# A change to a kernel

A Trainium2 kernel in raw Bass. Each change is traced through the code before it is run; then its result is given, and at the end why.

## The inputs

From the reference program:

~~~python
kernel_name = 'mk_seq_preln_d1_jaxref_r8_3b8beb'
~~~

The reference program's inputs, by name, type and shape:

~~~text
L0_attn_x: float32 [2, 1024, 512]
L0_attn_wq: float32 [4096, 512]
L0_attn_wk: float32 [1024, 512]
L0_attn_wv: float32 [1024, 512]
L0_attn_wo: float32 [512, 4096]
L0_ffn_gate_q: int32 [1792, 512]
L0_ffn_gate_absmax: float32 [14336]
L0_ffn_up_q: int32 [1792, 512]
L0_ffn_up_absmax: float32 [14336]
L0_ffn_down_q: int32 [512, 1792]
L0_ffn_down_absmax: float32 [14336]
~~~

## The kernel

This version passes the check below. Parts that the changes do not touch are left out, as marked.

~~~python
from contextlib import ExitStack
import concourse.bass as bass
import concourse.mybir as mybir
import numpy as np
F32 = mybir.dt.float32
F32R = mybir.dt.float32r
I32 = mybir.dt.int32
ALU = mybir.AluOpType
ACT = mybir.ActivationFunctionType
AX = mybir.AxisListType
P = 128
BATCH, SEQ, D = 2, 1024, 512
N_KV, GROUP, HD, WINDOW = 8, 4, 128, 64
M_FFN, QBLOCK = 1792, 64
EPS = 1e-5
SCALE = float(HD) ** -0.5
MASKED = -1.0e30
KC = D // P
STEP = 512
TILES = BATCH * SEQ // P
SEQ_TILES = SEQ // P
ITS = BATCH * N_KV
STEPS = 2 * ITS
BLOCKS = STEP // QBLOCK
BANKS = BLOCKS // 2
MT = M_FFN // P
PAIRS = MT // 2
CH = 256
NF_CHUNKS = 3 * D // CH
NF_PER_STEP = NF_CHUNKS // 2
NF_ITS = MT
V_AT, K_AT, Q_AT = 0, KC * HD, 2 * KC * HD
QKV_COLS = Q_AT + KC * GROUP * HD
WO_COLS = GROUP * D
NF_LINES = [
# ... lines 36 to 44 left out
def times(i, c, per, off):
    const = c * per + off
    assert const >= 0
    return const if i is None else i * (2 * per) + const
def of_pair(i, p, per, off):
    return per * p + off if i is None else i * per + (per * p + off)
def build(nc, x, w_qkv, w_o, codes, absmax, out):
    ctx = ExitStack()
    with ctx:
        w_ffn = nc.dram_tensor("w_ffn_dram", (MT, P, 3 * D), F32).ap()
        sems = {}
        def sem(name):
            if name not in sems:
                sems[name] = ctx.enter_context(nc.semaphore(name))
            return sems[name]
        def sb(stack, name, shape, dt=F32):
            return stack.enter_context(nc.sbuf_tensor(name, shape, dt))
        resid = sb(ctx, "resid", [P, TILES, D])
        ident = sb(ctx, "ident", [P, P])
        stats = sb(ctx, "stats", [P, TILES, 6])
        meanvar = sb(ctx, "meanvar", [P, TILES, 2])
# ... lines 66 to 72 left out
            nf_q = sb(nf4, "nf_q", [P, 2, CH], I32)
            nf_am = sb(nf4, "nf_am", [P, 2, CH])
            nf_line = sb(nf4, "nf_line", [P, 2, 8, CH])
        wf_hi = sb(ctx, "wf_hi", [P, 2, 3, D], F32R)
        wf_lo = sb(ctx, "wf_lo", [P, 2, 3, D], F32R)
        with ExitStack() as att:
            xnT_hi = sb(att, "xnT_hi", [P, KC, SEQ], F32R)
            xnT_lo = sb(att, "xnT_lo", [P, KC, SEQ], F32R)
            qkv_hi = sb(att, "qkv_hi", [P, QKV_COLS], F32R)
            qkv_lo = sb(att, "qkv_lo", [P, QKV_COLS], F32R)
            wo_hi = sb(att, "wo_hi", [P, GROUP, D], F32R)
            wo_lo = sb(att, "wo_lo", [P, GROUP, D], F32R)
            qT = sb(att, "qT", [P, GROUP // 2, BLOCKS, 2, QBLOCK])
            kT = sb(att, "kT", [P, 2, WINDOW + STEP])
            vT = sb(att, "vT", [P, 2, WINDOW + STEP])
            vwin_hi = sb(att, "vwin_hi", [P, BLOCKS, HD], F32R)
            vwin_lo = sb(att, "vwin_lo", [P, BLOCKS, HD], F32R)
            masked_s = sb(att, "masked_s", [P, 2, 4, P])
            probs = sb(att, "probs", [P, 2, 4, P])
            pT_hi = sb(att, "pT_hi", [P, 2, 2, 2 * P], F32R)
            pT_lo = sb(att, "pT_lo", [P, 2, 2, 2 * P], F32R)
            oT_hi = sb(att, "oT_hi", [P, GROUP, STEP], F32R)
            oT_lo = sb(att, "oT_lo", [P, GROUP, STEP], F32R)
            mask = sb(att, "mask", [P, 2, P])
            rowmax = sb(att, "rowmax", [P, 2, 4])
            negmax = sb(att, "negmax", [P, 2, 4])
            rowsum = sb(att, "rowsum", [P, 2, 4])
            rsum = sb(att, "rsum", [P, 2, 4])
        with ExitStack() as ffn:
            x2T = [[sb(ffn, f"x2T{b}_{part}", [P, KC, SEQ], F32R) for part in ("hi", "lo")]
                   for b in range(BATCH)]
            hT_hi = sb(ffn, "hT_hi", [P, 2, TILES * P], F32R)
            hT_lo = sb(ffn, "hT_lo", [P, 2, TILES * P], F32R)
            silu_g = sb(ffn, "silu_g", [P, 2, STEP])
            h_full = sb(ffn, "h_full", [P, 2, STEP])
        def bank_pair(name):
            return [ctx.enter_context(nc.psum_tensor(f"{name}{k}", [P, STEP], F32)) for k in range(2)]
        ps_r, ps_s, ps_p, ps_o = (bank_pair(n) for n in ("ps_r", "ps_s", "ps_p", "ps_o"))
        def o_slot(oT, j):
            return oT[:, :, 2 * QBLOCK * j:2 * QBLOCK * (j + 1)].rearrange("p h (b q) -> p b h q", b=2)
        def o_psum(j):
            return ps_o[j % 2][:].rearrange("p (b h q) -> p b h q", b=2, h=GROUP)
        block = ctx.enter_context(nc.Block())
        @block.sync
        def _(sp):
            def load_x(t0, t1):
                sp.dma_start(resid[:, t0:t1, :],
                             x[P * t0:P * t1, :].rearrange("(t p) d -> p t d", p=P)
                             ).then_inc(sem(f"x_loaded{t0}"), 16)
            def load_qkv(i, it, g):
                sp.wait_ge(sem("wo_split"), times(i, 2 * it, 2, 0))
                sp.dma_start(w_raw[:], w_qkv[g]).then_inc(sem("raw_loaded"), 16)
            def load_wo(i, it, g):
                sp.wait_ge(sem("qkv_split"), times(i, 2 * it, 3, 6))
                sp.dma_start(w_raw[:, 0:WO_COLS], w_o[g]).then_inc(sem("raw_loaded"), 16)
            def nf_place(i, it, m):
                col = m * CH
                return (bass.ds(it if i is None else i + it, 1), slice(col, col + CH))
            def nf_load(i, it, m):
                tile, cols = nf_place(i, it, m)
                if i is not None or it or m >= 2:
                    sp.wait_ge(sem("nf_lines_done"), times(i, 2 * it, NF_PER_STEP, m - 1))
                    sp.wait_ge(sem("nf_dequantised"), times(i, 2 * it, NF_PER_STEP, m - 1))
                loaded = sem(f"nf_loaded{m % 2}")
                sp.dma_start(nf_q[:, m % 2, :], codes[tile, :, cols].rearrange("o p c -> (o p) c")
                             ).then_inc(loaded, 16)
                for half in range(2):
                    sp.dma_start(nf_am[64 * half:64 * half + 64, m % 2, :],
                                 absmax[tile, half, cols].broadcast_to([64, CH])).then_inc(loaded, 16)
            def nf_store(i, it, m):
                tile, cols = nf_place(i, it, m)
                sp.wait_ge(sem("nf_dequantised"), times(i, 2 * it, NF_PER_STEP, m + 1))
                sp.dma_start(w_ffn[tile, :, cols].rearrange("o p c -> (o p) c"),
                             nf_line[:, m % 2, 0, :]).then_inc(sem(f"nf_stored{m % 2}"), 16)
            def iteration(i, it, g, next_g, nf):
                if nf:
                    nf_load(i, it, 0)
                    if i is not None or it:
                        nf_store(i, it - 1, NF_CHUNKS - 1)
                load_wo(i, it, g)
                for m in range(1, NF_CHUNKS) if nf else ():
                    nf_load(i, it, m)
                    if m == NF_CHUNKS - 1 and next_g is not None:
                        load_qkv(i, it + 1, next_g)
                    nf_store(i, it, m - 1)
                if not nf and next_g is not None:
                    load_qkv(i, it + 1, next_g)
            for t in range(4):
# ... lines 161 to 164 left out
            load_x(8, 16)
            iteration(None, 0, 0, 1, True)
            with sp.Fori(0, N_KV - 2) as i:
                iteration(i, 1, group(i, 1), group(i, 2), True)
            iteration(None, N_KV - 1, N_KV - 1, 0, True)
            with sp.Fori(0, NF_ITS - N_KV) as i:
                iteration(i, N_KV, group(i, 0), group(i, 1), True)
            nf_store(None, NF_ITS - 1, NF_CHUNKS - 1)
            iteration(None, NF_ITS, NF_ITS - N_KV, NF_ITS - N_KV + 1, False)
# ... lines 174 to 188 left out
        def _(pool):
            pool.memset(ident[:], 0.0).then_inc(sem("ident_zero"), 1)
            pool.wait_ge(sem("ident_zero"), 1)
            pool.affine_select(out=ident[:], in_=ident[:], compare_op=ALU.not_equal, fill=1.0, base=0,
                               pattern=[[-1, P]], channel_multiplier=1).then_inc(sem("ident_ready"), 1)
            pool.memset(mask[:], 0.0).then_inc(sem("mask_zero"), 1)
# ... lines 195 to 211 left out
            def waits_end():
                pool.sem_inc(sem("pool_waits"), 1)
            def split_qkv(i, it, at, to):
                last = QKV_COLS // 512
                if i is None and it == 0:
                    pool.wait_ge(sem("raw_loaded" if at else "first_vk_loaded"), 16)
                elif at == 0:
                    pool.wait_ge(sem("raw_loaded"), times(i, 2 * it, 16, 16))
                    if i is not None or it > 0:
                        pool.wait_ge(sem("proj_ready"), times(i, 2 * it, 6, 0))
                for k in range(at, to):
                    cols = slice(512 * k, 512 * k + 512)
                    if k == at:
                        waits_end()
                    pool.tensor_scalar(qkv_hi[:, cols], w_raw[:, cols], 1.0, 0.0, ALU.mult, ALU.add
                                       ).then_inc(sem("qkv_rounded"), 1)
                    pool.wait_ge(sem("qkv_rounded"), times(i, 2 * it, last // 2, k + 1))
                    pool.tensor_tensor(qkv_lo[:, cols], w_raw[:, cols], qkv_hi[:, cols].bitcast(F32),
                                       ALU.subtract).then_inc(sem("qkv_split"), 1)
            def split_wo(i, it):
                pool.wait_ge(sem("raw_loaded"), times(i, 2 * it, 16, 32))
                if i is not None or it > 0:
                    pool.wait_ge(sem("out_ready"), times(i, 2 * it, 4, 0))
                waits_end()
                for k in range(GROUP):
                    raw = w_raw[:, D * k:D * k + D]
                    pool.tensor_scalar(wo_hi[:, k, :], raw, 1.0, 0.0, ALU.mult, ALU.add
                                       ).then_inc(sem("wo_rounded"), 1)
                    pool.wait_ge(sem("wo_rounded"), times(i, 2 * it, GROUP // 2, k + 1))
                    pool.tensor_tensor(wo_lo[:, k, :], raw, wo_hi[:, k, :].bitcast(F32),
                                       ALU.subtract).then_inc(sem("wo_split"), 1)
            def nf_lines(i, it, m):
                q = nf_q[:, m % 2, :]
                pool.wait_ge(sem(f"nf_loaded{m % 2}"), times(i, 2 * it, 72, 48 * (m // 2 + 1)))
                if i is not None or it or m >= 2:
                    pool.wait_ge(sem(f"nf_stored{m % 2}"), times(i, 2 * it, 24, 16 * (m // 2)))
                waits_end()
                L = [nf_line[:, m % 2, j, :] for j in range(8)]
                pool.tensor_scalar(L[3], q, 1.0, -7.0, ALU.mult, ALU.add).then_inc(sem("nf_shifted"), 1)
                pool.tensor_scalar(L[7], q, 1.0, -8.0, ALU.mult, ALU.add).then_inc(sem("nf_shifted"), 1)
                pool.wait_ge(sem("nf_shifted"), times(i, 2 * it, NF_CHUNKS, 2 * (m + 1)))
                waits_end()
                for j in (0, 1, 2, 4, 5, 6):
                    shift, slope, intercept = NF_LINES[j]
                    last = pool.tensor_scalar(L[j], {0: q, 7: L[3], 8: L[7]}[shift], slope, intercept,
                                              ALU.mult, ALU.add)
                last.then_inc(sem("nf_six_lines"), 1)
                pool.wait_ge(sem("nf_six_lines"), times(i, 2 * it, NF_PER_STEP, m + 1))
                waits_end()
                for j in (3, 7):
                    _, slope, intercept = NF_LINES[j]
                    last = pool.tensor_scalar(L[j], L[j], slope, intercept, ALU.mult, ALU.add)
                last.then_inc(sem("nf_lines_done"), 1)
            def normalise(i, c, j):
                pool.wait_ge(sem("rsum_ready"), times(i, c, 4, j + 1))
                p = probs[:, j % 2]
                pool.tensor_tensor(p, p, rsum[:, j % 2, :, None].broadcast_to([P, 4, P]),
                                   ALU.mult).then_inc(sem("normalised"), 1)
            def iteration(i, it, nf, next_nf, last=False):
                c = 2 * it
                for m in range(1, NF_PER_STEP) if nf else ():
                    nf_lines(i, it, m)
                for j in range(BANKS):
                    normalise(i, c, j)
                if nf:
                    nf_lines(i, it, NF_PER_STEP)
                split_wo(i, it)
                for m in range(NF_PER_STEP + 1, NF_CHUNKS) if nf else ():
                    nf_lines(i, it, m)
                if not last:
                    split_qkv(i, it + 1, 0, 2)
                for j in range(BANKS):
                    normalise(i, c + 1, j)
                    if not last:
                        split_qkv(i, it + 1, j + 2, j + 3)
                if next_nf:
                    nf_lines(i, it + 1, 0)
            split_qkv(None, 0, 0, 2)
            split_qkv(None, 0, 2, QKV_COLS // 512)
            nf_lines(None, 0, 0)
            iteration(None, 0, True, True)
            with pool.Fori(0, NF_ITS - 2) as i:
                iteration(i, 1, True, True)
            iteration(None, NF_ITS - 1, True, False)
            iteration(None, NF_ITS, False, False)
            iteration(None, NF_ITS + 1, False, False, last=True)
            def split_wf(i, off, kinds, name):
                n = 2 * len(kinds)
                waits_end()
                for a, (t, m) in enumerate((t, m) for t in range(2) for m in kinds):
                    raw = wf_raw[:, t, m, :]
                    pool.tensor_scalar(wf_hi[:, t, m, :], raw, 1.0, 0.0, ALU.mult, ALU.add
                                       ).then_inc(sem(name + "_rounded"), 1)
                    pool.wait_ge(sem(name + "_rounded"), (off * n + a + 1) if i is None else i * n + (off * n + a + 1))
                    pool.tensor_tensor(wf_lo[:, t, m, :], raw, wf_hi[:, t, m, :].bitcast(F32),
                                       ALU.subtract).then_inc(sem(name + "_split"), 1)
            def wf_down(i, off):
                split_wf(i, off, (2,), "down")
            def round_h(i, off):
                for n in range(8):
                    tb, t = n // 2, n % 2
                    pool.wait_ge(sem("h_ready"), (8 * off + n + 1) if i is None else i * 8 + (8 * off + n + 1))
                    waits_end()
                    pool.tensor_scalar(hT_hi[:, t, STEP * tb:STEP * tb + STEP], h_full[:, t, :],
                                       1.0, None, ALU.mult).then_inc(sem("h_rounded"), 1)
# ... lines 317 to 328 left out
        def _(act):
            def copy(out_, in_):
                return act.activation(out_, in_, ACT.Copy)
            def stds(t0, t1, n):
                act.wait_ge(sem("var_ready"), n)
                act.wait_ge(sem("eps_ready"), 1)
                act.activation(std[:, t0:t1], meanvar[:, t0:t1, 1], ACT.Sqrt, bias=eps[:, 0:1]
                               ).then_inc(sem("std_ready"), 1)
            def norm_hi(n, hi, ps, at):
                act.wait_ge(sem("xnT_ready"), n + 1)
                copy(hi[:, :, at * P:at * P + P],
                     ps[n % 2][:].rearrange("p (k t) -> p k t", k=KC)).then_inc(sem("xnT_rounded"), 1)
            def norm1_hi(t):
                norm_hi(t, xnT_hi, ps_s, t % SEQ_TILES)
            def norm2_hi(t):
                norm_hi(TILES + t, x2T[t // SEQ_TILES][0], ps_s if t < 4 else ps_r, t % SEQ_TILES)
            def step(i, c, first=False, extra={}):
                u = c % 2
                def point(name):
                    for f, t in extra.get(name, ()):
                        f(t)
                act.wait_ge(sem("proj_ready"), times(i, c, 6, 1))
                if not first:
                    act.wait_ge(sem("vwin_ready"), times(i, c, 2, 0))
                else:
                    act.wait_ge(sem("pad_zero"), 1)
                ps = ps_r[0]
                if u == 0:
                    copy(vT[:, 1, 0:WINDOW], ps[:, STEP - WINDOW:STEP])
                copy(vT[:, u, WINDOW:], ps[:]).then_inc(sem("v_copied"), 1)
                act.wait_ge(sem("proj_ready"), times(i, c, 6, 2))
                if not first:
                    act.wait_ge(sem("score_ready"), times(i, c, 4, 0))
                ps = ps_r[1]
                if u == 0:
                    copy(kT[:, 1, 0:WINDOW], ps[:, STEP - WINDOW:STEP])
                copy(kT[:, u, WINDOW:], ps[:]).then_inc(sem("qk_copied"), 1)
                point("keys")
                for h in range(GROUP):
                    act.wait_ge(sem("proj_ready"), times(i, c, 6, 3 + h))
                    copy(qT[:, h // 2, :, h % 2, :], ps_r[h % 2][:].rearrange(
                        "p (b q) -> p b q", b=BLOCKS)).then_inc(sem("qk_copied"), 1)
                    k = h
                    if k >= 2:
                        continue
                    act.wait_ge(sem("vwin_ready"), times(i, c, 2, k + 1))
                    if not first:
                        act.wait_ge(sem("pv_ready"), times(i, c, 4, 0))
                    copy(vwin_hi[:, 4 * k:4 * k + 4, :], ps_p[k][:].rearrange("p (w d) -> p w d", w=4)
                         ).then_inc(sem("vwin_rounded"), 1)
                    point(f"query{h}")
                def exps(j):
                    act.wait_ge(sem("negmax_ready"), times(i, c, 4, j + 1))
                    if not first or j >= 2:
                        act.wait_ge(sem("pT_ready"), times(i, c, 4, j - 1))
                    for t in range(4):
                        last = act.activation(probs[:, j % 2, t, :], masked_s[:, j % 2, t, :], ACT.Exp,
                                              bias=negmax[:, j % 2, t:t + 1], scale=SCALE,
                                              accum_out=rowsum[:, j % 2, t:t + 1])
                    last.then_inc(sem("exp_done"), 1)
                def pT(j):
                    act.wait_ge(sem("pT_ready"), times(i, c, 4, j + 1))
                    if not first or j >= 2:
                        act.wait_ge(sem("pv_ready"), times(i, c, 4, j - 1))
                    copy(pT_hi[:, j % 2], ps_p[j % 2][:].rearrange("p (b q) -> p b q", b=2)
                         ).then_inc(sem("pT_rounded"), 1)
                def oT(j):
                    act.wait_ge(sem("pv_ready"), times(i, c, 4, j + 1))
                    if not first:
                        act.wait_ge(sem("out_ready"), times(i, c - 1, 4, j + 1))
                    copy(o_slot(oT_hi, j), o_psum(j)).then_inc(sem("oT_rounded"), 1)
                exps(0)
                exps(1)
                pT(0)
                exps(2)
                pT(1)
                exps(3)
                oT(0)
                pT(2)
                oT(1)
                point("out3")
                pT(3)
                oT(2)
                point("values2")
                oT(3)
                point("values3")
            def boundary(t):
                return {"out3": [(norm1_hi, t)], "values2": [(norm1_hi, t + 1)],
                        "values3": [(norm1_hi, t + 2), (norm1_hi, t + 3)]}, second_half(t)
            def second_half(t):
                return {"keys": [(norm1_hi, t + 4), (norm1_hi, t + 5)],
                        "query0": [(norm1_hi, t + 6), (norm1_hi, t + 7)]}
            stds(0, 4, 4)
            for t in range(4):
                norm1_hi(t)
            stds(4, SEQ_TILES, SEQ_TILES)
            step(None, 0, True, second_half(0))
            step(None, 1)
            with act.Fori(0, N_KV - 2) as i:
                step(i, 2)
                step(i, 3)
            step(None, 2 * N_KV - 2)
            stds(SEQ_TILES, TILES, TILES)
            before, after = boundary(SEQ_TILES)
            step(None, 2 * N_KV - 1, extra=before)
            step(None, 2 * N_KV, extra=after)
            step(None, 2 * N_KV + 1)
            with act.Fori(0, NF_ITS - N_KV - 1) as i:
                step(i, 2 * N_KV + 2)
                step(i, 2 * N_KV + 3)
# ... lines 439 to 441 left out
            step(None, STEPS - 2)
            step(None, STEPS - 1, extra={"values2": [(norm2_hi, 0)], "values3": [(norm2_hi, 1)]})
            stds(SEQ_TILES, SEQ_TILES + 4, TILES + SEQ_TILES + 4)
            norm2_hi(2)
            norm2_hi(3)
            def silu(i, p, n):
                act.wait_ge(sem("gate_ready"), of_pair(i, p, 8, n + 1))
                if n >= 2:
                    act.wait_ge(sem("h_ready"), of_pair(i, p, 8, n - 1))
                act.activation(silu_g[:, n % 2, :], ps_s[n % 2][:], ACT.Silu
                               ).then_inc(sem("silu_ready"), 1)
            for tb in range(4):
# ... lines 454 to 461 left out
                if tb < 3:
                    norm2_hi(t + 2)
                    norm2_hi(t + 3)
            with act.Fori(0, PAIRS - 1) as i:
                for n in range(8):
                    silu(i, 1, n)
        @block.vector
        def _(dve):
            def variances(t, n):
                dve.bn_stats(stats[:, t, :], resid[:, t, :]).then_inc(sem("stats_ready"), 1)
                dve.wait_ge(sem("stats_ready"), n + 1)
                dve.bn_aggr(meanvar[:, t, :], stats[:, t, :]).then_inc(sem("var_ready"), 1)
            def rstds(t0, t1, n):
                dve.wait_ge(sem("std_ready"), n)
                dve.reciprocal(rstd[:, t0:t1], std[:, t0:t1]).then_inc(sem("rstd_ready"), 1)
            def normalise(t, n, r):
                dve.wait_ge(sem("rstd_ready"), r)
                if n >= 2:
                    dve.wait_ge(sem("xnT_ready"), n - 1)
                dve.tensor_scalar(xn[:, n % 2, :], resid[:, t, :], meanvar[:, t, 0:1], rstd[:, t:t + 1],
                                  ALU.subtract, ALU.mult).then_inc(sem("xn_ready"), 1)
            def norm_lo(n, lo, hi, ps, at):
                dve.wait_ge(sem("xnT_rounded"), n + 1)
                cols = slice(at * P, at * P + P)
                dve.tensor_tensor(lo[:, :, cols], ps[n % 2][:].rearrange("p (k t) -> p k t", k=KC),
                                  hi[:, :, cols].bitcast(F32), ALU.subtract
                                  ).then_inc(sem("xnT_split"), 1)
            def normalise1(t):
                normalise(t, t, min(t // 4, 2) + 1)
            def norm1_lo(t):
                norm_lo(t, xnT_lo, xnT_hi, ps_s, t % SEQ_TILES)
            def normalise2(t):
                normalise(t, TILES + t, 3 + max(t // 4, 1))
            def norm2_lo(t):
                hi, lo = x2T[t // SEQ_TILES]
                norm_lo(TILES + t, lo, hi, ps_s if t < 4 else ps_r, t % SEQ_TILES)
            def rest(lo, ps, hi):
                return dve.tensor_tensor(lo, ps, hi.bitcast(F32), ALU.subtract)
            def nf_least(i, it, m):
                L = [nf_line[:, m % 2, j, :] for j in range(8)]
                dve.wait_ge(sem("nf_lines_done"), times(i, 2 * it, NF_PER_STEP, m + 1))
                dve.scalar_tensor_tensor(L[0], L[0], 0.0, L[1], ALU.min, ALU.min)
                dve.tensor_tensor(L[2], L[2], L[3], ALU.min)
                dve.scalar_tensor_tensor(L[4], L[4], 0.0, L[5], ALU.max, ALU.max)
                dve.tensor_tensor(L[6], L[6], L[7], ALU.max).then_inc(sem("nf_quarters"), 1)
            def nf_combine(i, it, m):
                L = [nf_line[:, m % 2, j, :] for j in range(8)]
                dve.wait_ge(sem("nf_quarters"), times(i, 2 * it, NF_PER_STEP, m + 1))
                dve.tensor_tensor(L[1], L[0], L[2], ALU.min)
                dve.tensor_tensor(L[5], L[4], L[6], ALU.max).then_inc(sem("nf_halves"), 1)
                dve.wait_ge(sem("nf_halves"), times(i, 2 * it, NF_PER_STEP, m + 1))
                dve.tensor_tensor(L[3], L[1], L[5], ALU.add).then_inc(sem("nf_coded"), 1)
                dve.wait_ge(sem("nf_coded"), times(i, 2 * it, NF_PER_STEP, m + 1))
                dve.tensor_tensor(L[0], L[3], nf_am[:, m % 2, :], ALU.mult
                                  ).then_inc(sem("nf_dequantised"), 1)
            def step(i, c, nf, first=False, extra={}):
                u = c % 2
                def point(name):
                    for f, t in extra.get(name, ()):
                        f(t)
                def vwin(k):
                    dve.wait_ge(sem("vwin_rounded"), times(i, c, 2, k + 1))
                    w = slice(4 * k, 4 * k + 4)
                    rest(vwin_lo[:, w, :], ps_p[k][:].rearrange("p (w d) -> p w d", w=4),
                         vwin_hi[:, w, :]).then_inc(sem("vwin_split"), 1)
                def softmax(j):
                    dve.wait_ge(sem("score_ready"), times(i, c, 4, j + 1))
                    if not first or j >= 2:
                        dve.wait_ge(sem("exp_done"), times(i, c, 4, j - 1))
                    m = mask[:, 0:2] if u == 0 and j == 0 else mask[:, 1:2].broadcast_to([P, 2, P])
                    s = masked_s[:, j % 2]
                    dve.tensor_tensor(s.rearrange("p (b g) k -> p b g k", b=2),
                                      ps_s[j % 2][:].rearrange("p (b g k) -> p b g k", b=2, g=2),
                                      m[:, :, None, :].broadcast_to([P, 2, 2, P]),
                                      ALU.add).then_inc(sem("masked"), 1)
                    dve.wait_ge(sem("masked"), times(i, c, 4, j + 1))
                    dve.tensor_reduce(rowmax[:, j % 2, :], s, AX.X, ALU.max).then_inc(sem("max_ready"), 1)
                    dve.wait_ge(sem("max_ready"), times(i, c, 4, j + 1))
                    dve.tensor_scalar(negmax[:, j % 2, :], rowmax[:, j % 2, :], -SCALE, None, ALU.mult
                                      ).then_inc(sem("negmax_ready"), 1)
                def recip(j):
                    dve.wait_ge(sem("exp_done"), times(i, c, 4, j + 1))
                    if not first or j >= 2:
                        dve.wait_ge(sem("normalised"), times(i, c, 4, j - 1))
                    dve.reciprocal(rsum[:, j % 2, :], rowsum[:, j % 2, :]).then_inc(sem("rsum_ready"), 1)
                def pT(j):
                    dve.wait_ge(sem("pT_rounded"), times(i, c, 4, j + 1))
                    rest(pT_lo[:, j % 2], ps_p[j % 2][:].rearrange("p (b q) -> p b q", b=2), pT_hi[:, j % 2]
                         ).then_inc(sem("pT_split"), 1)
                def oT(j):
                    dve.wait_ge(sem("oT_rounded"), times(i, c, 4, j + 1))
                    rest(o_slot(oT_lo, j), o_psum(j), o_slot(oT_hi, j)).then_inc(sem("oT_split"), 1)
                def add_out(k):
                    if not first:
                        residual(i, c, k)
                def nf_parts(*parts):
                    for k in parts if nf else ():
                        (nf_combine if k % 2 else nf_least)(i, c // 2, u * NF_PER_STEP + k // 2)
                point("start")
                nf_parts(*(() if first else (0, 1)))
                vwin(0)
                vwin(1)
                nf_parts(*((0, 1) if first else (2, 3, 4)))
                softmax(0)
                softmax(1)
                add_out(0)
                recip(0)
                softmax(2)
                recip(1)
                softmax(3)
                add_out(1)
                pT(0)
                nf_parts(*((2, 3) if first else (5,)))
                recip(2)
                pT(1)
                add_out(2)
                recip(3)
                oT(0)
                pT(2)
                oT(1)
                add_out(3)
                point("out3")
                pT(3)
                oT(2)
                point("values2")
                oT(3)
                nf_parts(*((4, 5) if first else ()))
                point("values3")
            def residual(i, c, k):
                dve.wait_ge(sem("out_ready"), times(i, c - 1, 4, k + 1))
                u = (c - 1) % 2
                seq = 0 if c - 1 < STEPS // 2 else SEQ_TILES
                r = resid[:, seq + 4 * u + k, :]
                dve.tensor_tensor(r, ps_r[k % 2][:], r, ALU.add).then_inc(sem("out_added"), 1)
            def variances_of(t0, t1, before):
                return [(lambda t: variances(t, before + t), t) for t in range(t0, t1)]
            def second_half(t):
                return {"start": [(norm1_lo, t + 4), (norm1_lo, t + 5), (normalise1, t + 6),
                                  (normalise1, t + 7), (norm1_lo, t + 6), (norm1_lo, t + 7)]}
            dve.memset(eps[:], EPS).then_inc(sem("eps_ready"), 1)
            for t in range(4):
                dve.wait_ge(sem(f"x_loaded{t}"), 16)
                variances(t, t)
            rstds(0, 4, 1)
            for t in range(4):
                normalise1(t)
                if t:
                    norm1_lo(t - 1)
            norm1_lo(3)
            dve.wait_ge(sem("x_loaded4"), 16)
            for t in range(4, SEQ_TILES):
                variances(t, t)
            rstds(4, SEQ_TILES, 2)
            normalise1(4)
            normalise1(5)
            step(None, 0, True, True, second_half(0))
            dve.wait_ge(sem("x_loaded8"), 16)
            step(None, 1, True, extra={"start": variances_of(8, 10, 0), "out3": variances_of(10, 12, 0)})
            with dve.Fori(0, N_KV - 2) as i:
                step(i, 2, True)
                step(i, 3, True)
            step(None, 2 * N_KV - 2, True,
                 extra={"start": variances_of(12, 14, 0), "out3": variances_of(14, 16, 0)})
            rstds(SEQ_TILES, TILES, 3)
            t = SEQ_TILES
            step(None, 2 * N_KV - 1, True, extra={
                "start": [(normalise1, t), (normalise1, t + 1)],
                "out3": [(norm1_lo, t), (normalise1, t + 2)],
                "values2": [(norm1_lo, t + 1), (normalise1, t + 3)],
                "values3": [(norm1_lo, t + 2), (norm1_lo, t + 3), (normalise1, t + 4), (normalise1, t + 5)]})
            step(None, 2 * N_KV, True, extra=second_half(t))
            step(None, 2 * N_KV + 1, True)
            with dve.Fori(0, NF_ITS - N_KV - 1) as i:
                step(i, 2 * N_KV + 2, True)
                step(i, 2 * N_KV + 3, True)
            dve.wait_ge(sem("out_added"), 4 * STEPS // 2)
            step(None, 2 * NF_ITS, False, extra={"start": variances_of(0, 4, TILES)})
            step(None, 2 * NF_ITS + 1, False, extra={"start": variances_of(4, 8, TILES)})
            step(None, STEPS - 2, False)
            rstds(0, SEQ_TILES, 4)
            step(None, STEPS - 1, False, extra={
                "start": [(normalise2, 0), (normalise2, 1)],
                "values2": [(norm2_lo, 0), (normalise2, 2)],
                "values3": [(norm2_lo, 1), (normalise2, 3)]})
            def second_variances(t0, count):
                dve.wait_ge(sem("out_added"), count)
                for t in range(t0, t0 + 4):
                    variances(t, TILES + t)
# ... lines 650 to 660 left out
            def inner(i, p, n):
                dve.wait_ge(sem("up_ready"), of_pair(i, p, 8, n + 1))
                dve.wait_ge(sem("silu_ready"), of_pair(i, p, 8, n + 1))
                if n >= 2:
                    dve.wait_ge(sem("h_split"), of_pair(i, p, 8, n - 1))
                dve.tensor_tensor(h_full[:, n % 2, :], ps_p[n % 2][:], silu_g[:, n % 2, :], ALU.mult
                                  ).then_inc(sem("h_ready"), 1)
            def inner_lo(i, p, n):
                cols = slice(STEP * (n // 2), STEP * (n // 2) + STEP)
                dve.wait_ge(sem("h_rounded"), of_pair(i, p, 8, n + 1))
                dve.tensor_tensor(hT_lo[:, n % 2, cols], h_full[:, n % 2, :],
                                  hT_hi[:, n % 2, cols].bitcast(F32), ALU.subtract
                                  ).then_inc(sem("h_split"), 1)
            def down(i, p, t0, t1):
                for t in range(t0, t1):
                    dve.wait_ge(sem("down_ready"), of_pair(i, p, TILES, t + 1))
                    r = resid[:, t, :]
                    dve.tensor_tensor(r, ps_o[t % 2][:], r, ALU.add).then_inc(sem("down_added"), 1)
# ... lines 679 to 710 left out
        def _(pe):
            def product(ps, parts):
                n = 3 * len(parts)
                a = 0
                for (s_hi, s_lo), (m_hi, m_lo) in parts:
                    for s, m in ((s_hi, m_hi), (s_hi, m_lo), (s_lo, m_hi)):
                        last = pe.matmul(ps, s, m, start=(a == 0), stop=(a == n - 1))
                        a += 1
                return last
            def transposes(n, ps):
                pe.wait_ge(sem("xn_ready"), n + 1)
                if n >= 2:
                    pe.wait_ge(sem("xnT_split"), n - 1)
                for k in range(KC):
                    last = pe.transpose(ps[n % 2][:, k * P:k * P + P], xn[:, n % 2, k * P:k * P + P], ident[:])
                last.then_inc(sem("xnT_ready"), 1)
            def tile1(t):
                if t in (SEQ_TILES, SEQ_TILES + 1):
                    pe.wait_ge(sem("masked"), 4 * STEPS // 2 - 1 + t % 2)
                transposes(t, ps_s)
            def tile2(t):
                if t < 2:
                    pe.wait_ge(sem("masked"), 4 * STEPS - 1 + t)
                transposes(TILES + t, ps_s if t < 4 else ps_r)
            def project(i, c, at, width, cols, bank):
                toks = slice(STEP * (c % 2), STEP * (c % 2) + STEP)
                def part(w, k):
                    a = at + k * width + cols
                    return w[:, a:a + HD]
                product(ps_r[bank][:], [
                    ((part(qkv_hi, k), part(qkv_lo, k)), (xnT_hi[:, k, toks], xnT_lo[:, k, toks]))
                    for k in range(KC)]).then_inc(sem("proj_ready"), 1)
            def values_of(i, c):
                if c % 2 == 0:
                    pe.wait_ge(sem("qkv_split"), times(i, c, 3, 1))
                if i is not None or c >= 2:
                    pe.wait_ge(sem("out_added"), times(i, c - 2, 4, 3))
                project(i, c, V_AT, HD, 0, 0)
            def keys_of(i, c):
                if i is not None or c >= 2:
                    pe.wait_ge(sem("out_added"), times(i, c - 2, 4, 4))
                if c % 2 == 0:
                    pe.wait_ge(sem("qkv_split"), times(i, c, 3, 2))
                project(i, c, K_AT, HD, 0, 1)
            def step(i, c, first=False, ahead=True, extra={}):
                u = c % 2
                def point(name):
                    for f, t in extra.get(name, ()):
                        f(t)
                def windows(k):
                    if not first:
                        pe.wait_ge(sem("pT_split"), times(i, c, 4, k - 1))
                    for w in range(4):
                        b = 4 * k + w
                        last = pe.transpose(ps_p[k][:, w * HD:w * HD + HD],
                                            vT[:, u, QBLOCK * b:QBLOCK * b + 2 * WINDOW], ident[:])
                    last.then_inc(sem("vwin_ready"), 1)
                point("keys")
                for h in range(GROUP):
                    if h == 0:
                        pe.wait_ge(sem("v_copied"), times(i, c, 1, 1))
                        if u == 0:
                            pe.wait_ge(sem("qkv_split"), times(i, c, 3, 6))
                    else:
                        pe.wait_ge(sem("qk_copied"), times(i, c, 5, h))
                    project(i, c, Q_AT, GROUP * HD, h * HD, h % 2)
                    if h < 2:
                        windows(h)
                        point(f"query{h}")
                def scores(j, g):
                    if g == 0 and (not first or j >= 2):
                        pe.wait_ge(sem("masked"), times(i, c, 4, j - 1))
                    if g == 0 and j < 2 and i is None and c % (2 * N_KV) == 0:
                        pe.wait_ge(sem("xnT_split"), SEQ_TILES * (c // (2 * N_KV) + 1))
                    for b in range(2):
                        keys = slice(QBLOCK * (2 * j + b), QBLOCK * (2 * j + b) + 2 * WINDOW)
                        at = (2 * b + g) * P
                        last = pe.matmul(ps_s[j % 2][:, at:at + P],
                                         qT[:, g, 2 * j + b].rearrange("p h q -> p (h q)"),
                                         kT[:, u, keys], start=True, stop=True)
                    if g == 1:
                        last.then_inc(sem("score_ready"), 1)
                def probs_T(j):
                    pe.wait_ge(sem("normalised"), times(i, c, 4, j + 1))
                    if j >= 2:
                        pe.wait_ge(sem("pT_split"), times(i, c, 4, j - 1))
                    else:
                        pe.wait_ge(sem("vwin_split"), times(i, c, 2, j + 1))
                    for t in range(4):
                        last = pe.transpose(ps_p[j % 2][:, t * P:t * P + P], probs[:, j % 2, t, :], ident[:])
                    last.then_inc(sem("pT_ready"), 1)
                def values(j):
                    pe.wait_ge(sem("pT_split"), times(i, c, 4, j + 1))
                    pe.wait_ge(sem("vwin_split"), times(i, c, 2, j // 2 + 1))
                    if not first or j >= 2:
                        pe.wait_ge(sem("oT_split"), times(i, c, 4, j - 1))
                    for b in range(2):
                        last = product(ps_o[j % 2][:, b * 2 * P:(b + 1) * 2 * P], [
                            ((vwin_hi[:, 2 * j + b, :], vwin_lo[:, 2 * j + b, :]),
                             (pT_hi[:, j % 2, b, :], pT_lo[:, j % 2, b, :]))])
                    last.then_inc(sem("pv_ready"), 1)
                def out_tile(k):
                    if not first:
                        outputs(i, c, k)
                pe.wait_ge(sem("qk_copied"), times(i, c, 5, 3))
                scores(0, 0)
                scores(1, 0)
                pe.wait_ge(sem("qk_copied"), times(i, c, 5, 5))
# ... lines 819 to 825 left out
                out_tile(1)
                if first:
                    values_of(i, c + 1)
                    keys_of(i, c + 1)
# ... lines 830 to 835 left out
                out_tile(3)
                point("out3")
                probs_T(3)
                values(2)
                point("values2")
                if ahead and not first:
                    values_of(i, c + 1)
                values(3)
                point("values3")
                if ahead and not first:
                    keys_of(i, c + 1)
            def outputs(i, c, k):
# ... lines 848 to 850 left out
                if k < 2:
                    if c < STEPS:
                        pe.wait_ge(sem("qk_copied"), times(i, c, 5, 4 + k))
                    else:
                        pe.wait_ge(sem("out_added"), times(i, c - 2, 4, 3 + k))
                else:
                    pe.wait_ge(sem("out_added"), times(i, c - 1, 4, k - 1))
                t = slice(k * P, k * P + P)
                product(ps_r[k % 2][:], [((oT_hi[:, h, t], oT_lo[:, h, t]), (wo_hi[:, h, :], wo_lo[:, h, :]))
                                         for h in range(GROUP)]).then_inc(sem("out_ready"), 1)
            def second_half(t):
                return {"keys": [(tile1, t + 4), (tile1, t + 5)], "query0": [(tile1, t + 6), (tile1, t + 7)]}
            def first_values_keys(c, tiles):
                pe.wait_ge(sem("xnT_split"), tiles)
                values_of(None, c)
                keys_of(None, c)
# ... lines 867 to 869 left out
            first_values_keys(0, 4)
            step(None, 0, True, extra=second_half(0))
            step(None, 1)
            with pe.Fori(0, N_KV - 2) as i:
# ... lines 874 to 876 left out
            t = SEQ_TILES
            step(None, 2 * N_KV - 1, ahead=False, extra={
                "out3": [(tile1, t)], "values2": [(tile1, t + 1)],
                "values3": [(tile1, t + 2), (tile1, t + 3)]})
            first_values_keys(2 * N_KV, t + 4)
            step(None, 2 * N_KV, extra=second_half(t))
            step(None, 2 * N_KV + 1)
            with pe.Fori(0, N_KV - 2) as i:
                step(i, 2 * N_KV + 2)
                step(i, 2 * N_KV + 3)
            step(None, STEPS - 2)
            step(None, STEPS - 1, ahead=False, extra={"values2": [(tile2, 0)], "values3": [(tile2, 1)]})
            outputs(None, STEPS, 0)
            outputs(None, STEPS, 1)
# ... lines 891 to 894 left out
            def gate_up(i, p, tb, t, m):
                n = 2 * tb + t
                toks = slice(STEP * (tb % 2), STEP * (tb % 2) + STEP)
                x_hi, x_lo = x2T[tb // 2]
                ps, ready, free = ((ps_s, "gate_ready", "silu_ready"), (ps_p, "up_ready", "h_ready"))[m]
                if n >= 2:
                    pe.wait_ge(sem(free), of_pair(i, p, 8, n - 1))
                product(ps[n % 2][:], [
                    ((wf_hi[:, t, m, k * P:k * P + P], wf_lo[:, t, m, k * P:k * P + P]),
                     (x_hi[:, k, toks], x_lo[:, k, toks])) for k in range(KC)]).then_inc(sem(ready), 1)
            def down(i, p):
                pe.wait_ge(sem("down_split"), of_pair(i, p, 2, 2))
                for t in range(TILES):
                    pe.wait_ge(sem("h_split"), of_pair(i, p, 8, 2 * (t // 4) + 2))
                    if t >= 2:
                        pe.wait_ge(sem("down_added"), of_pair(i, p, TILES, t - 1))
                    tt = slice(t * P, t * P + P)
                    product(ps_o[t % 2][:], [
                        ((hT_hi[:, a, tt], hT_lo[:, a, tt]), (wf_hi[:, a, 2, :], wf_lo[:, a, 2, :]))
                        for a in range(2)]).then_inc(sem("down_ready"), 1)
# ... lines 915 to 933 left out
def group(i, off):
    return i + off
def kernel(**inputs):
    import concourse.bacc as bacc
    from concourse.bass_utils import run_bass_kernel_spmd
    def by_chunk(w, rows, cols):
        return w.reshape(rows // P, P, cols).transpose(1, 0, 2).reshape(P, -1)
# ... lines 941 to 961 left out
    args = [nc.dram_tensor(k, v.shape, mybir.dt.from_np(v.dtype), kind="ExternalInput").ap()
            for k, v in arrays.items()]
    out = nc.dram_tensor("out_dram", (BATCH * SEQ, D), F32, kind="ExternalOutput").ap()
# ... lines 965 to 968 left out
~~~

## The check

Each version is built for the chip and then run in the instruction-level simulator with its race detector on. The run must end, and the outputs must be finite and agree with the reference within bounds. A version can fail by a data race, a semaphore race, a deadlock, NaN or inf, wrong values, a read of memory that it has not written, or a refusal by the build. The simulator fills memory that was never written with NaN and refuses most reads of bytes that still belong to an earlier tile.

## Change 1, to the kernel above

~~~diff
--- before.py
+++ after.py
@@ -88,7 +88,7 @@
             vwin_hi = sb(att, "vwin_hi", [P, BLOCKS, HD], F32R)
             vwin_lo = sb(att, "vwin_lo", [P, BLOCKS, HD], F32R)
             masked_s = sb(att, "masked_s", [P, 2, 4, P])
-            probs = sb(att, "probs", [P, 2, 4, P])
+            probs = sb(att, "probs", [P, BANKS, 4, P])
             pT_hi = sb(att, "pT_hi", [P, 2, 2, 2 * P], F32R)
             pT_lo = sb(att, "pT_lo", [P, 2, 2, 2 * P], F32R)
             oT_hi = sb(att, "oT_hi", [P, GROUP, STEP], F32R)
@@ -96,8 +96,8 @@
             mask = sb(att, "mask", [P, 2, P])
             rowmax = sb(att, "rowmax", [P, 2, 4])
             negmax = sb(att, "negmax", [P, 2, 4])
-            rowsum = sb(att, "rowsum", [P, 2, 4])
-            rsum = sb(att, "rsum", [P, 2, 4])
+            rowsum = sb(att, "rowsum", [P, BANKS, 4])
+            rsum = sb(att, "rsum", [P, BANKS, 4])
         with ExitStack() as ffn:
             x2T = [[sb(ffn, f"x2T{b}_{part}", [P, KC, SEQ], F32R) for part in ("hi", "lo")]
                    for b in range(BATCH)]
@@ -264,8 +264,8 @@
                 last.then_inc(sem("nf_lines_done"), 1)
             def normalise(i, c, j):
                 pool.wait_ge(sem("rsum_ready"), times(i, c, 4, j + 1))
-                p = probs[:, j % 2]
-                pool.tensor_tensor(p, p, rsum[:, j % 2, :, None].broadcast_to([P, 4, P]),
+                p = probs[:, j]
+                pool.tensor_tensor(p, p, rsum[:, j, :, None].broadcast_to([P, 4, P]),
                                    ALU.mult).then_inc(sem("normalised"), 1)
             def iteration(i, it, nf, next_nf, last=False):
                 c = 2 * it
@@ -282,8 +282,8 @@
                     split_qkv(i, it + 1, 0, 2)
                 for j in range(BANKS):
                     normalise(i, c + 1, j)
-                    if not last:
-                        split_qkv(i, it + 1, j + 2, j + 3)
+                    if not last and j:
+                        split_qkv(i, it + 1, (2, 4, 5)[j - 1], (4, 5, 6)[j - 1])
                 if next_nf:
                     nf_lines(i, it + 1, 0)
             split_qkv(None, 0, 0, 2)
@@ -379,12 +379,12 @@
                     point(f"query{h}")
                 def exps(j):
                     act.wait_ge(sem("negmax_ready"), times(i, c, 4, j + 1))
-                    if not first or j >= 2:
-                        act.wait_ge(sem("pT_ready"), times(i, c, 4, j - 1))
+                    if not first:
+                        act.wait_ge(sem("pT_ready"), times(i, c, 4, 0))
                     for t in range(4):
-                        last = act.activation(probs[:, j % 2, t, :], masked_s[:, j % 2, t, :], ACT.Exp,
+                        last = act.activation(probs[:, j, t, :], masked_s[:, j % 2, t, :], ACT.Exp,
                                               bias=negmax[:, j % 2, t:t + 1], scale=SCALE,
-                                              accum_out=rowsum[:, j % 2, t:t + 1])
+                                              accum_out=rowsum[:, j, t:t + 1])
                     last.then_inc(sem("exp_done"), 1)
                 def pT(j):
                     act.wait_ge(sem("pT_ready"), times(i, c, 4, j + 1))
@@ -399,8 +399,8 @@
                     copy(o_slot(oT_hi, j), o_psum(j)).then_inc(sem("oT_rounded"), 1)
                 exps(0)
                 exps(1)
+                exps(2)
                 pT(0)
-                exps(2)
                 pT(1)
                 exps(3)
                 oT(0)
@@ -541,9 +541,9 @@
                                       ).then_inc(sem("negmax_ready"), 1)
                 def recip(j):
                     dve.wait_ge(sem("exp_done"), times(i, c, 4, j + 1))
-                    if not first or j >= 2:
-                        dve.wait_ge(sem("normalised"), times(i, c, 4, j - 1))
-                    dve.reciprocal(rsum[:, j % 2, :], rowsum[:, j % 2, :]).then_inc(sem("rsum_ready"), 1)
+                    if not first:
+                        dve.wait_ge(sem("normalised"), times(i, c, 4, 0))
+                    dve.reciprocal(rsum[:, j, :], rowsum[:, j, :]).then_inc(sem("rsum_ready"), 1)
                 def pT(j):
                     dve.wait_ge(sem("pT_rounded"), times(i, c, 4, j + 1))
                     rest(pT_lo[:, j % 2], ps_p[j % 2][:].rearrange("p (b q) -> p b q", b=2), pT_hi[:, j % 2]
@@ -561,7 +561,8 @@
                 nf_parts(*(() if first else (0, 1)))
                 vwin(0)
                 vwin(1)
-                nf_parts(*((0, 1) if first else (2, 3, 4)))
+                point("windows")
+                nf_parts(*(() if first else (2, 3, 4)))
                 softmax(0)
                 softmax(1)
                 add_out(0)
@@ -569,11 +570,11 @@
                 softmax(2)
                 recip(1)
                 softmax(3)
+                recip(2)
                 add_out(1)
                 pT(0)
-                nf_parts(*((2, 3) if first else (5,)))
-                recip(2)
                 pT(1)
+                nf_parts(*((0, 1) if first else (5,)))
                 add_out(2)
                 recip(3)
                 oT(0)
@@ -585,7 +586,7 @@
                 oT(2)
                 point("values2")
                 oT(3)
-                nf_parts(*((4, 5) if first else ()))
+                nf_parts(*((2, 3, 4, 5) if first else ()))
                 point("values3")
             def residual(i, c, k):
                 dve.wait_ge(sem("out_ready"), times(i, c - 1, 4, k + 1))
@@ -614,14 +615,14 @@
             rstds(4, SEQ_TILES, 2)
             normalise1(4)
             normalise1(5)
-            step(None, 0, True, True, second_half(0))
             dve.wait_ge(sem("x_loaded8"), 16)
-            step(None, 1, True, extra={"start": variances_of(8, 10, 0), "out3": variances_of(10, 12, 0)})
+            step(None, 0, True, True, {**second_half(0), "windows": variances_of(8, 12, 0)})
+            step(None, 1, True)
             with dve.Fori(0, N_KV - 2) as i:
                 step(i, 2, True)
                 step(i, 3, True)
             step(None, 2 * N_KV - 2, True,
-                 extra={"start": variances_of(12, 14, 0), "out3": variances_of(14, 16, 0)})
+                 extra={"windows": variances_of(12, 14, 0), "out3": variances_of(14, 16, 0)})
             rstds(SEQ_TILES, TILES, 3)
             t = SEQ_TILES
             step(None, 2 * N_KV - 1, True, extra={
@@ -797,7 +798,7 @@
                     else:
                         pe.wait_ge(sem("vwin_split"), times(i, c, 2, j + 1))
                     for t in range(4):
-                        last = pe.transpose(ps_p[j % 2][:, t * P:t * P + P], probs[:, j % 2, t, :], ident[:])
+                        last = pe.transpose(ps_p[j % 2][:, t * P:t * P + P], probs[:, j, t, :], ident[:])
                     last.then_inc(sem("pT_ready"), 1)
                 def values(j):
                     pe.wait_ge(sem("pT_split"), times(i, c, 4, j + 1))
~~~

### Trace

1. Hunks in order.
   - `probs` goes from 2 to `BANKS` = 4 slots; `rowsum` and `rsum` do the same.
   - Pool `normalise` indexes `probs[:, j]` and `rsum[:, j]`.
   - Pool `iteration`: the six `split_qkv` chunks are regrouped as 0–2 before the loop, then 2–4, 4–5, 5–6 at j = 1, 2, 3.
   - ACT `exps`: its `pT_ready` wait becomes `times(i, c, 4, 0)`, skipped when `first`; writes go to slot j; `exps(2)` moves before `pT(0)`.
   - DVE `recip`: its `normalised` wait becomes `times(i, c, 4, 0)`; slot j.
   - DVE `step`: a new point "windows"; `recip(2)` moves up; in the first step, `nf_parts` (0,1) moves from before `softmax(0)` to after `pT(1)`, and (2,3), (4,5) become (2,3,4,5) after `oT(3)`.
   - DVE calls: the `x_loaded8` wait and the variances 8–15 move earlier or to "windows".
   - PE `probs_T` reads `probs[:, j]`.

2. Space. `probs` grows by 2·4·128·4 = 4096 B, `rowsum` and `rsum` by 32 B each.
   - `att` after: xnT 32768 + qkv 24576 + wo 16384 + qT 8192 + kT/vT 9216 + vwin 8192 + masked_s 4096 + probs 8192 + pT 8192 + oT 16384 + mask 1024 + small 192 = 137408 B.
   - Common printed: resid 32768 + ident 512 + stats 384 + meanvar 128 + wf_hi/lo 24576 = 58368 B. `wf_hi` is allocated after the `nf4` stack closes.
   - Printed sum: 195776 B. The Trainium skill's SBUF page leaves about 208 KiB = 212992 B usable. `xn` (4096 by its use) and a 3072-column `w_raw` (12288) give 212160 B, plus about 132 B for std, rstd and eps: about 212292 B.
   - The declarations of these last buffers are left out, so the total is not settled. On this estimate it fits by about 700 B.

3. Is a `probs` slot overwritten too early? `exps(j)` in step c waits `pT_ready` ≥ 4c, which means all four `probs_T` of step c−1 completed. Those follow `normalised`, which follows `rsum_ready`, so `rowsum[j]` has also been consumed. In step c each slot has one writer round. The Pool rewrite in place follows `rsum_ready` j+1, and PE waits `normalised` j+1. Closed by `act.wait_ge(sem("pT_ready"), times(i, c, 4, 0))`.

4. Is `rsum[j]` rewritten while Pool still reads it? `recip` waits `normalised` ≥ 4c, so every step c−1 multiplication has ended. `masked_s` and `negmax` keep two slots, and `softmax(j)` still waits `exp_done` ≥ 4c+j−1, which covers `exps(j-2)`. No overlap.

5. Does the earlier `exps(2)` block ACT? It needs `negmax_ready` 3 from `softmax(2)`, which needs `exp_done` 1 and `score_ready` 3. `softmax(2)` stands before `pT(0)` on DVE. Whether PE issues scores 2 before `probs_T(0)` lies in left-out lines 819–825, so this is not pursued on its own.

6. `split_qkv` regrouping. j = 1 gives chunks 2,3; j = 2 gives 4; j = 3 gives 5. All six are done once and in order, so `qkv_split` still reaches 6 per iteration. The `at == 0` waits are in the unchanged `split_qkv(i, it + 1, 0, 2)` call. Counts agree.

7. Variances. `variances_of(8, 12, 0)` in step 0 waits `stats_ready` 9…12, and tiles 0–7 have issued eight before it; "windows" of step 2·N_KV−2 continues with 13, 14, then "out3" gives 15, 16. `stds(SEQ_TILES, TILES, TILES)` still finds 16. `x_loaded8` is waited before step 0, and its load does not depend on DVE in the printed calls. The order holds.

8. The moved `nf_parts` in the first step: who waits for `nf_dequantised` 1 meanwhile? Constants: `NF_CHUNKS` = 3·512/256 = 6, `NF_PER_STEP` = 3.
   - Pool prologue: `nf_lines(None, 0, 0)` sets `nf_lines_done` = 1.
   - Pool `iteration(None, 0, True, True)` starts with `for m in range(1, NF_PER_STEP)`, so `nf_lines` 1 and 2, and only then `normalise(i, c, 0)`.
   - `nf_lines` with m = 1 waits `nf_loaded1` ≥ 48 and has no store wait. It passes, and `nf_lines_done` = 2.
   - `nf_lines` with m = 2 waits `nf_loaded0` ≥ 48·2 = 96. After the m = 0 load it stands at 48. It also waits `nf_stored0` ≥ 16.

9. What raises those two? On SP, `nf_load(None, 0, 2)` waits `nf_dequantised` ≥ `times(None, 0, 3, 1)` = 1. `nf_store(None, 0, 0)` also waits `nf_dequantised` ≥ 1. The only increment of `nf_dequantised` is the last line of DVE `nf_combine`, and the first one comes from k = 1 in `nf_parts`.

10. Where does DVE reach k = 1 in step 0? Before the change it came from `(0, 1) if first` ahead of `softmax(0)`, with nothing of step 0's softmax in front. After it, the sequence is softmax 0, 1, `recip(0)`, `softmax(2)`, `recip(1)`, `softmax(3)`, `recip(2)`, `pT(0)`, `pT(1)`, then `nf_parts(0, 1)`.
    - DVE `pT(0)` waits `pT_rounded` ≥ 1.
    - ACT `pT(0)` waits `pT_ready` ≥ 1 before incrementing it.
    - PE `probs_T(0)` waits `normalised` ≥ 1.
    - Pool `normalise(None, 0, 0)` makes that 1, but it sits behind `nf_lines` with m = 2.
    - That needs `nf_loaded0` = 96 and `nf_stored0` = 16, hence `nf_dequantised` ≥ 1, which sits behind DVE `pT(0)`.

    The Trainium skill's PSUM page says ScalarE, VectorE and GpSimdE queues are strict FIFO, so neither the Pool nor the DVE wait can be passed by later work.

11. Could another path open the cycle? `recip` raises `rsum_ready`, which Pool cannot act on. `point("windows")` carries only variances, and `second_half(0)` only normalisation. SP is at `nf_load` with m = 2, or before it. No printed line outside the ring increments `nf_dequantised`, `nf_stored0` or `normalised`.

12. Weighing. The slot changes are ordered by steps 3 and 4, and space appears to fit. The cycle of steps 8–10 is met in step 0 on every schedule: DVE → ACT → PE → Pool → SP → DVE, with `normalised` and `nf_dequantised` both at 0. A build refusal for space is a small remaining possibility. The forecast is a deadlock in the first step.

Verdict before the run: it deadlocks (chance of passing: 3 in 100).

### Result

The version deadlocked.

~~~text
DeadlockException: Deadlock detected!
simulate(): machine quiescent with 28 timeline(s) still parked — deadlock:
  core 0 I-1445: parked on SemWait { wait: SyncWait { sync_type: semaphore, id: 154, ant_name: Some("pT_ready"), wait_mode: sem_ge_imm, wait_value: Some(1), wait_reg: None }, receive_overhead_ns: 8 }
  core 0 I-2758: parked on SemWait { wait: SyncWait { sync_type: semaphore, id: 155, ant_name: Some("pT_rounded"), wait_mode: sem_ge_imm, wait_value: Some(1), wait_reg: None }, receive_overhead_ns: 7 }
[cut]
~~~

## Trying a fix

Step 10 found this fault. `pT_ready` at 1 is ACT's `pT(0)` and `pT_rounded` at 1 is DVE's; the message is cut before Pool and SP. The repair must put the first `nf_parts` (0, 1) back ahead of `softmax(0)`.

~~~diff
--- before.py
+++ after.py
@@ -563,5 +563,5 @@
                 vwin(1)
                 point("windows")
-                nf_parts(*(() if first else (2, 3, 4)))
+                nf_parts(*((0, 1) if first else (2, 3, 4)))
                 softmax(0)
                 softmax(1)
@@ -575,5 +575,5 @@
                 pT(0)
                 pT(1)
-                nf_parts(*((0, 1) if first else (5,)))
+                nf_parts(*(() if first else (5,)))
                 add_out(2)
                 recip(3)
~~~

`nf_dequantised` reaches 1 from the Pool prologue's lines alone, so the m = 2 lines precede `normalise` without a ring. Pool asks for `nf_dequantised` 2 only in `nf_lines` with m = 3, behind all four multiplications of step 0, so (2, 3, 4, 5) may stay after `oT(3)`. The run reached the simulator, so space fits, and ACT at `pT(0)` had passed `exps(2)`. A race in the wider slots, hidden so far, is the remaining risk, and a small one. Chance of passing: 90 in 100.

The patched version passed the check.

The pass confirms that the ring of step 10 is gone and that the wider slots and the moved `exps(2)` and `recip(2)` pass together; no hunk is proven alone, and the patched version was not run on a chip. It cures the fault. It gives up the late place of parts (0, 1) in the first step; (2, 3, 4, 5) stay after `oT(3)`. The "must" of the try is too strict: the message shows DVE at `pT(0)`, so every wait ahead of it was met without parts (0, 1), and any place for them ahead of `pT(0)` would break the ring too (not run). Pool asks for `nf_dequantised` 2 only through `nf_loaded1` and `nf_stored1`, which SP raises; no printed Pool line waits on `nf_dequantised` itself.

## Why change 1 failed

A wait at the head of an in-order queue must be met by work that does not stand behind that same wait, either on its own queue or through the waits of other engines. The Trainium skill's PSUM page makes the ScalarE, VectorE and GpSimdE queues strict FIFO, so none of their waits can be overtaken. In the passing kernel the unchanged Pool and SP lines were protected by parts (0, 1) standing before `softmax(0)`. A chip would hang on the same circular waits (not run).

The trace in hindsight. The forecast was right, by the real cause; steps 8 to 10 decided it, and their counts hold. Step 1 is false at "the variances 8–15 move earlier or to "windows"": tiles 14 and 15 stay at "out3", tiles 12 and 13 go to "windows", and tiles 8 to 11 go to "windows" of step 0. Its list also leaves out that the later steps run part (5,) after `pT(1)` and no longer between `pT(0)` and `recip(2)`; the patched version keeps that move and passed. Step 7 has the right counts.

Step 2 estimated buffers whose declarations are left out. The patched version has the same allocations and passed, so space is settled. Step 5 left the unseen place of the PE scores open. ACT's wait in `pT(0)` stands behind `exps(2)`, so `softmax(2)` had run and its scores did not wait for `probs_T(0)`. The slot and ordering checks of steps 3 and 4 agree with the patched version, which keeps those lines.

To carry over. When work that another engine waits for is moved later on an in-order queue, list the waits now in front of it and follow each back. If one of them can be met only after that work's own increment, here `nf_dequantised` at 1, the program deadlocks.
